# A change to a kernel

A Trainium2 kernel in raw Bass. Each change is traced through the code before it is run; then its result is given, and at the end why.

## The inputs

From the reference program:

~~~python
kernel_name = 'mk_conv_seq_d2_conv_nchw256_7ca1c2'
~~~

The reference program's inputs, by name, type and shape:

~~~text
x: float32 [4, 256, 64, 64]
L0_conv_w1: float32 [16, 256]
L0_conv_b1: float32 [16]
L1_conv_weights: float32 [256, 256, 3, 3]
L1_conv_gamma: float32 [256]
L1_conv_beta: float32 [256]
~~~

## The kernel

This version passes the check below. Parts that the changes do not touch are left out, as marked.

~~~python
from contextlib import ExitStack
import numpy as np
import concourse.bass as bass
from concourse import mybir
F32 = mybir.dt.float32
F32R = mybir.dt.float32r
BF16 = mybir.dt.bfloat16
I16 = mybir.dt.int16
ALU = mybir.AluOpType
ACT = mybir.ActivationFunctionType
AX = mybir.AxisListType
ds = bass.ds
NB, C, H, W = 4, 256, 64, 64
N = H * W
CT = C // 128
KF = 16
KE = 3 * KF
KS = KE + 2
S0 = 64
MT = N // 128
QC = 512
QT = QC // 128
CH = N // QC
NT = NB * CH
GM = 2
# ... lines 26 to 32 stand in the diff
XP = 6
XB = 3
XG = MT // 4
DEN = 10.0
EPS = 1e-5
TAPS = 9
PW = W + 2
UR = 16
UN = H // UR
UP = UR // 2
VK = 4
VLEN = VK * CT * UP * PW
PADLEN = CT * (UR + 2) * PW
# ... lines 46 to 49 left out
def load_x2(sp, x2d, b, to, sems):
    view = x2d.rearrange("(b t p n) -> b t p n", t=CT, p=128, n=N)
    per = UR * W
    for k in range(UN):
        for c in range(CT):
            sp.dma_start(to[:, c, k * per:(k + 1) * per], view[b, c, :, k * per:(k + 1) * per]
                         ).then_inc(sems[k], 16)
def sign_unit(nc, act, b, u, r, r_in, due, pads, signed, tiles=range(CT)):
    lo, hi = max(u * UR - 1, 0), min((u + 1) * UR + 1, H)
    for k in range(lo // UR, (hi - 1) // UR + 1):
        act.wait_ge(r_in[k], due)
    row = lo - (u * UR - 1)
    for c in tiles:
        nc.scalar.activation(pads[u % 2][:, c, row:row + hi - lo, 1:1 + W],
                             r[:, c, lo * W:hi * W].rearrange("p (h w) -> p h w", w=W),
                             ACT.Sign).then_inc(signed, 1)
def transform_unit(nc, pad, v, v_done):
    d = [pad[:, :, k:k + 2 * UP - 1:2, :] for k in range(4)]
    nc.gpsimd.tensor_tensor(v[:, 0], d[0], d[2], ALU.subtract)
# ... lines 69 to 75 stand in the diff
    V = [v_view(An), v_view(Bn)]
    sw = [xn[:, c, TAPS * C:TAPS * C * 3 // 2].bitcast(BF16).rearrange("p (t o) -> p t o", o=C) for c in range(CT)]
    with ExitStack() as ctx:
        def sb(name, shape, dt):
            return ctx.enter_context(nc.sbuf_tensor(name, shape, dt))
        def ps(name, shape, dt=F32):
            return ctx.enter_context(nc.psum_tensor(name, shape, dt))
        def sem(name):
            return ctx.enter_context(nc.semaphore(name))
        T = [T0, sb("T1", [128, N], F32R)]
        U = [sb(f"U{k}", [128, QC], F32R) for k in range(2)]
        xh = sb("xh", [128, MT, C], F32R)
        xl = sb("xl", [128, MT, C], F32R)
        P = sb("P", [128, 2, GW], F32)
        Ph = sb("Ph", [128, RP, GW], F32R)
        Pl = sb("Pl", [128, RP, GW], F32R)
# ... lines 92 to 124 stand in the diff
        fp_done = sem("fp_done")
        f1_done = sem("f1_done")
        t_done = sem("t_done")
# ... lines 128 to 134 stand in the diff
        negm_done = sem("negm_done")
        dd_done = sem("dd_done")
# ... lines 137 to 155 stand in the diff
        xh_done = sem("xh_done")
        xl_done = sem("xl_done")
        outer_done = sem("outer_done")
        inner_done = sem("inner_done")
        PA = G * (NT - 2)
        steps = [divmod(n, G) for n in range(-LAG, NG)]
        xb = x.rearrange("(b t p n) -> b p t n", t=CT, p=128, n=N)
        def projected(t, g):
            b, q = divmod(t, CH)
            if t >= 0 and b < NB - 1 and 1 <= q <= 4 and g in (5, 12):
                return (b + 1) * SL + (q - 1) * 2 + (g == 12)
            return None
        def split_at(t, g):
            b, q = divmod(t, CH)
            if t < 0 or q not in (0, CH - 1):
                return None
            n = g + (G if q == 0 else 0) - 3
            nxt = b if q == 0 else b + 1
            if n % 3 or not 0 <= n // 3 < XG or not 0 < nxt < NB:
                return None
            return nxt * XG + n // 3
        block = ctx.enter_context(nc.Block())
        @block.sync
        def _(sp):
            def load_piece(s):
                if s >= XP:
                    sp.wait_ge(f_filled, s - XP + 1)
                b, sl = divmod(s, SL)
                sp.dma_start(xp[s % XP], xb[b, :, :, sl * 512:(sl + 1) * 512]).then_inc(xp_in[s % XP], 16)
            def load_xt(m):
                if m >= XB:
                    sp.wait_ge(xl_done, m - XB + 1)
                at = m * (4 * 128 * C)
                sp.dma_start(landed[m % XB].rearrange("p k c -> p (k c)"),
                             xt[at:at + 4 * 128 * C].rearrange("(p n) -> p n", p=128)).then_inc(xt_in[m % XB], 16)
            def load_res(t):
                b, q = divmod(t, CH)
                if t >= 2:
                    sp.wait_ge(x2_stored, 16 * (t - 1))
                sp.dma_start(xres[:, t % 2], xb[b, :, :, q * QC:(q + 1) * QC]).then_inc(xres_in[t % 2], 16)
            def scan_rows(t):
# ... lines 197 to 203 stand in the diff
                    sp.dma_start(U[t % 2][S0 + to * KF:S0 + (to + 1) * KF, :].bitcast(F32),
                                 T[b % 2][S0 + at * KF:S0 + (at + 1) * KF, s].bitcast(F32)).then_inc(us_in[t % 2], 16)
            def energy_rows(t):
                sp.wait_ge(us_in[t % 2], 48 * (t // 2 + 1))
                if t >= 2:
                    sp.wait_ge(e_done, G * (t - 1))
# ... lines 210 to 223 stand in the diff
                sp.dma_start(x2d.rearrange("(b t p n) -> b p t n", t=CT, p=128, n=N)[b, :, :, q * QC:(q + 1) * QC],
                             xres[:, t % 2]).then_inc(x2_stored, 16)
            sp.dma_start(w1s, w1r.rearrange("(t p) k -> p t k", p=128)).then_inc(w1_in, 16)
            load_piece(0)
            sp.dma_start(col[:], cols).then_inc(col_in, 16)
            for s in range(1, XP):
                load_piece(s)
            scan_rows(0)
# ... lines 232 to 238 stand in the diff
            for t in range(-1, NT):
                b, q = divmod(t, CH)
                for g in range(G):
                    if g == 1 and 0 <= t + 1 < NT:
                        energy_rows(t + 1)
                    if t == -1 and g in (2, 4, 6, 8):
# ... lines 245 to 252 stand in the diff
                        for s in range(2):
                            load_piece((b + 1) * SL + q * 2 + s)
                    if g == 9 and t + 3 < NT:
                        scan_rows(t + 3)
                    if g == 11 and 0 <= t + 1 < NT:
                        shift_rows(t + 1)
                    if t >= 0 and q == CH - 1 and b < NB - 1:
                        if g == 0:
                            for m in range(XB):
                                load_xt((b + 1) * XG + m)
                        if g in (6, 8, 12, 14):
                            load_xt((b + 1) * XG + {6: 3, 8: 4, 12: 5, 14: 6}[g])
                    if t > 0 and q == 0 and g == 2:
                        load_xt(b * XG + XG - 1)
                    if t == NT - 3 and g == 13:
                        for c in range(CT):
                            sp.dma_start(xn[:, c, 0:TAPS * C], wt[c]).then_inc(w_in, 16)
                    if t == NT - 2 and g == 4:
                        sp.wait_ge(w_signed, CT)
                        for c in range(CT):
                            sp.dma_start(xn[:, c, 0:TAPS * C], wn[c]).then_inc(w_in, 16)
# ... lines 274 to 280 stand in the diff
        def _(pe):
            held = [None]
            def project(s, bank):
                pe.wait_ge(xp_in[s % XP], 16 * (s // XP + 1))
                for c in range(CT):
                    mm = pe.matmul(bank[:, 0:512], w1s[:, c, :], xp[s % XP][:, c, :], start=c == 0, stop=c == CT - 1)
                mm.then_inc(f_filled, 1)
            def energy(e, k):
                t, g = divmod(e, G)
                b = t // CH
# ... lines 291 to 308 stand in the diff
                e, u = n + 2, n + LAG
                b = t // CH
                if u < G and u % 4 == 0:
# ... lines 312 to 318 stand in the diff
                    if held[0]:
                        pe.wait_ge(*held[0])
# ... lines 321 to 345 stand in the diff
                    else:
                        pe.wait_ge(p_done, n + 1)
                    pe.wait_ge(xl_done, b * XG + g // 2 + 1)
# ... lines 349 to 381 stand in the diff
                        held[0] = (fp_done, projected(t, g) + 1)
        @block.scalar
        def _(act):
            def exps(e):
                act.wait_ge(e_done, e + 1)
                if e >= 2:
                    act.wait_ge(pl_done, e - 1)
                mm = nc.scalar.activation(P[:, e % 2, :], ee[:], ACT.Exp)
# ... lines 390 to 402 stand in the diff
                    act.wait_ge(t_done, s - 1)
                nc.scalar.activation(Fp[s % 2][0:S0 + KE, :], bank[0:S0 + KE, 0:512], ACT.Identity,
                                     bias=col[0:S0 + KE, 0:1]).then_inc(fp_done, 1)
            act.wait_ge(col_in, 16)
            for t, g in steps:
                n = t * G + g
# ... lines 409 to 435 stand in the diff
                    nc.scalar.activation(sw[c].rearrange("p t o -> p (t o)"), xn[:, c, 0:TAPS * C],
                                         ACT.Sign).then_inc(w_signed, 1)
                if t == NT - 1 and g in (4, 6, 8, 10):
# ... lines 439 to 444 stand in the diff
                b, sl = divmod(s, SL)
                dve.wait_ge(fp_done, s + 1)
                if s >= 2:
                    dve.wait_ge(t_done, s - 1)
                if b >= 2:
                    dve.wait_ge(e_done, (b - 1) * CH * G)
                rows = slice(0, S0 + KE)
                nc.vector.tensor_copy(f1[s % 2][rows, :].bitcast(F32R), Fp[s % 2][rows, :]).then_inc(f1_done, 1)
                dve.wait_ge(f1_done, s + 1)
# ... lines 454 to 463 stand in the diff
                    dve.wait_ge(ph_done, e + 1)
# ... lines 465 to 512 stand in the diff
                    dve.wait_ge(w_signed, c + 1)
                    dve.wait_ge(xl_done, NB * XG)
                    nc.vector.tensor_copy(wk[:, c, 0, :, :], rows[0])
                    nc.vector.tensor_copy(wk[:, c, 3, :, :], rows[2])
                    nc.vector.tensor_tensor(wk[:, c, 1, :, :], rows[0], rows[2], ALU.add).then_inc(outer_done, 1)
                if part == 1:
                    dve.wait_ge(outer_done, c + 1)
                    nc.vector.tensor_tensor(wk[:, c, 2, :, :], wk[:, c, 1, :, :], rows[1],
                                            ALU.subtract).then_inc(inner_done, 1)
                if part == 2:
                    dve.wait_ge(inner_done, c + 1)
                    last = nc.vector.tensor_tensor(wk[:, c, 1, :, :], wk[:, c, 1, :, :], rows[1], ALU.add)
# ... lines 525 to 531 stand in the diff
                if u < G and u % 4 == 0:
# ... lines 533 to 547 stand in the diff
                    row_sum(t + 1)
                if projected(t, g) is not None:
                    make_t(projected(t, g))
                if t == NT - 2 and 3 <= g < 3 + 3 * CT:
                    make_weights(*divmod(g - 3, 3))
                if t == NT - 2 and g in (12, 13):
                    dve.wait_ge(w_in, 16 * 2 * CT)
# ... lines 555 to 582 stand in the diff
            for t, g in steps:
                n = t * G + g
                e = n + 2
                if 0 <= e < PA:
                    round_p(e)
                if 0 <= e < 4:
                    lower_x(4 + e)
                if g in (0, 1) and t >= 1:
                    add_x(t - 1, g)
                if split_at(t, g) is not None:
                    lower_x(split_at(t, g))
                if t == NT - 2 and g == 4:
                    pool.wait_ge(f_filled, NB * SL)
                    for k in range(2):
                        nc.gpsimd.memset((fw, tab)[k][:], 0.0).then_inc(pad_zero, 1)
                if t == NT - 1 and g in (8, 12):
# ... lines 599 to 601 left out
            for c in range(CT):
                add_x(NT - 1, c)
def convolution(nc, gb, x2d, out, shared):
# ... lines 605 to 607 left out
    xn, An, Bn, fw, tab, wk, al, sems = shared
# ... lines 609 to 614 left out
    with ExitStack() as ctx:
        def sb(name, shape, dt):
            return ctx.enter_context(nc.sbuf_tensor(name, shape, dt))
        def sem(name):
            return ctx.enter_context(nc.semaphore(name))
        xr = [xn, sb("xr1", [128, CT, N], F32), sb("xr2", [128, CT, N], F32)]
        Y = sb("Y", [128, CT, NB * N], I16)
# ... lines 622 to 630 left out
        pm = [[ctx.enter_context(nc.psum_tensor(f"pm{o}_{k}", [128, UP * W], F32)) for k in range(VK)]
              for o in range(CT)]
        g_in = sem("g_in")
        r_in = [r0_in] + [[sem(f"r_in{slot}_{k}") for k in range(UN)] for slot in (1, 2)]
# ... lines 635 to 659 left out
        def _(sp):
            sp.dma_start(g2[:], gb).then_inc(g_in, 16)
            load_x2(sp, x2d, 1, xr[1], r_in[1])
            load_x2(sp, x2d, 2, xr[2], r_in[2])
            sp.wait_ge(signed, CT * UN)
            sp.wait_ge(x2_stored, 16 * NT)
            load_x2(sp, x2d, 3, xr[0], r_in[0])
            view = x2d.rearrange("(b t p n) -> b t p n", t=CT, p=128, n=N)
            for h, home in enumerate(homes):
                c, k = divmod(h, UN)
# ... lines 670 to 676 left out
            for n, (b, c, k, r) in enumerate(pieces()):
# ... lines 678 to 682 left out
        def _(pool):
            nc.gpsimd.memset(none[:], 0.0).then_inc(none_done, 1)
            pool.wait_ge(none_done, 1)
            def unit(U, u, edges):
                pool.wait_ge(m_filled, (U - 1) * (VK * CT))
                if u == 0:
                    nc.gpsimd.tensor_tensor(pads[0][:, :, 0:1, :], none[:], none[:], ALU.add).then_inc(edge_done, 1)
                    pool.wait_ge(edge_done, edges)
                if u == UN - 1:
                    nc.gpsimd.tensor_tensor(pads[1][:, :, UR + 1:UR + 2, :], none[:], none[:],
                                            ALU.add).then_inc(edge_done, 1)
                    pool.wait_ge(edge_done, edges)
                pool.wait_ge(signed, U * CT + CT)
# ... lines 696 to 702 left out
        def _(act):
            for U in range(NB * UN):
                if U + 2 < NB * UN:
                    b, u = divmod(U + 2, UN)
                    act.wait_ge(v_done, U + 1)
                    sign_unit(nc, act, b, u, xr[SLOT[b]], r_in[SLOT[b]], 64 if b == 3 else 32, pads, signed)
                for o in range(CT):
                    n = U * CT + o
                    act.wait_ge(m_filled, VK * n + 1)
                    nc.scalar.copy(m1[:, o, :], pm[o][1][:]).then_inc(m1_done, 1)
            act.wait_ge(root_in, 1)
            nc.scalar.activation(SM(3), SM(2), ACT.Sqrt, bias=eps[:]).then_inc(root_done, 1)
            act.wait_ge(coef_done, 2)
            for b, c, k, r in pieces():
                if b:
                    act.wait_ge(r_in[SLOT[b]][k], 64 if b == 3 else 32)
                else:
                    act.wait_ge(home_in, 16 * len(homes))
                nc.scalar.activation(r, r, ACT.Identity, bias=sm[:, 9, c:c + 1]).then_inc(shift_added, 1)
        @block.tensor
        def _(pe):
            pe.wait_ge(wk_done, 1)
            with pe.Fori(0, NB * UN // 2) as h:
                for u in range(2):
                    pe.wait_ge(v_done, h * 2 + (u + 1))
                    for o in range(CT):
                        pe.wait_ge(y_done, h * (2 * CT) + (u * CT + o + 1))
                        for k in ORDER:
                            for c in range(CT):
                                for dx in range(3):
                                    mm = pe.matmul(pm[o][k][:], wk[:, c, k, dx, o * 128:(o + 1) * 128],
                                                   V[u][:, k, c, :, dx:dx + W],
                                                   start=c == 0 and dx == 0, stop=c == CT - 1 and dx == 2)
                            mm.then_inc(m_filled, 1)
        @block.vector
        def _(dve):
# ... lines 739 to 746 left out
            then(nc.vector.tensor_scalar(SM(0), al[:], 1.0 / (C * TAPS), None, ALU.mult))
            then(nc.vector.tensor_tensor(SM(1), SM(0), SM(0), ALU.mult))
            then(nc.vector.tensor_tensor(SM(5), SM(0), g2[:, 0:2], ALU.mult))
            with dve.Fori(0, NB * UN // 2) as h:
                for u in range(2):
                    for o in range(CT):
                        n = u * CT + o
                        y = Y[:, o, ds(h * (2 * PIECE) + u * PIECE, PIECE)]
                        rows = y.rearrange("p (r two w) -> p r two w", two=2, w=W)
                        dve.wait_ge(m1_done, h * (2 * CT) + (n + 1))
                        dve.wait_ge(m_filled, h * (2 * CT * VK) + (n * VK + 2))
                        nc.vector.tensor_tensor(plus[:], pm[o][2][:], m1[:, o, :], ALU.add).then_inc(half_done, 1)
                        nc.vector.tensor_tensor(minus[:], m1[:, o, :], pm[o][2][:],
                                                ALU.subtract).then_inc(half_done, 1)
                        dve.wait_ge(half_done, h * (4 * CT) + (2 * n + 2))
                        dve.wait_ge(m_filled, h * (2 * CT * VK) + (n * VK + 3))
                        nc.vector.scalar_tensor_tensor(
                            rows[:, :, 0, :], plus[:].rearrange("p (r w) -> p r w", w=W), 0.5,
                            pm[o][0][:].rearrange("p (r w) -> p r w", w=W), ALU.mult, ALU.add)
                        dve.wait_ge(m_filled, h * (2 * CT * VK) + (n * VK + 4))
                        nc.vector.scalar_tensor_tensor(
                            rows[:, :, 1, :], minus[:].rearrange("p (r w) -> p r w", w=W), 0.5,
                            pm[o][3][:].rearrange("p (r w) -> p r w", w=W), ALU.mult, ALU.subtract
# ... lines 770 to 774 left out
                                               ).then_inc(stats_done, 1)
            dve.wait_ge(stats_done, NB * UN * CT * 2)
            for c in range(CT):
                nc.vector.bn_aggr(mv[:, c, :], st[:, c, :, :].rearrange("p a s -> p (a s)")).then_inc(aggregated, 1)
            dve.wait_ge(aggregated, CT)
            nc.vector.tensor_tensor(SM(2), SM(1), mv[:, :, 1], ALU.mult).then_inc(root_in, 1)
            dve.wait_ge(root_done, 1)
            then(nc.vector.reciprocal(SM(4), SM(3)))
            then(nc.vector.tensor_tensor(SM(7), SM(5), SM(4), ALU.mult))
            then(nc.vector.tensor_tensor(SM(8), SM(7), mv[:, :, 0], ALU.mult))
            nc.vector.tensor_tensor(SM(9), g2[:, 2:4], SM(8), ALU.subtract).then_inc(coef_done, 2)
            for n, (b, c, k, r) in enumerate(pieces()):
# ... lines 787 to 793 stand in the diff
        def sem(name):
            return ctx.enter_context(nc.semaphore(name))
        with nc.sbuf_tensor("T0", [128, N], F32R) as T0:
            pass
        xn = sb("xn", [128, CT, N], F32)
        An = sb("An", [128, VLEN], BF16)
        Bn = sb("Bn", [128, VLEN], BF16)
        fw = sb("fw", [128, PADLEN // 2], F32)
        tab = sb("tab", [128, PADLEN // 2], F32)
        wk = sb("wk", [128, CT, VK, 3, C], BF16)
        al = sb("al", [128, CT], F32)
        sems = (sem("w_in"), sem("w_signed"), sem("wk_done"), sem("al_done"),
# ... lines 806 to 812 stand in the diff
    from concourse.bass_utils import run_bass_kernel_spmd as run
    f32 = np.float32
    w1, b1, w = (np.asarray(a) for a in (L0_conv_w1, L0_conv_b1, L1_conv_weights))
    w1r = np.zeros((C, 128), f32)
    cols = np.zeros((128, 2), f32)
    for base in (0, S0):
        for r, low in enumerate((0, 1, 0)):
            rows = slice(base + r * KF, base + (r + 1) * KF)
            w1r[:, rows] = w1.T
            cols[rows, 0] = b1
            cols[rows, 1] = -1.0 if low else 0.0
        cols[base + KE:base + KS, 0] = 1.0
    gb = np.concatenate([np.asarray(a).reshape(CT, 128).T for a in (L1_conv_gamma, L1_conv_beta)], axis=1)
# ... lines 826 to 838 stand in the diff
    return run(nc, [arrays], core_ids=[0]).results[0]["out"].reshape(NB, C, H, W)
~~~

## The check

Each version is built for the chip and then run in the instruction-level simulator with its race detector on. The run must end, and the outputs must be finite and agree with the reference within bounds. A version can fail by a data race, a semaphore race, a deadlock, NaN or inf, wrong values, a read of memory that it has not written, or a refusal by the build. The simulator fills memory that was never written with NaN and refuses most reads of bytes that still belong to an earlier tile. The race detector takes semaphore waits and drains, with what follows from them, as order. Queue order serves between TensorE's matmuls and transposes, except in the row-tile case below; on another engine it does not order a compute instruction's write after an earlier compute instruction's read, whatever the distance. It also counts as data races, when nothing orders them, two engines on one PSUM bank and 32-partition quadrant, reads included; two matmuls from different row tiles of one tiling mode into one bank and quadrant; and two Pool instructions in which different Q7 cores both read or both write the same 16 partitions, the cores being counted from each operand's start partition. A wait on an engine's compute instruction covers its earlier compute instructions. Most reads of SBUF or PSUM bytes last written under another tensor's name are refused, padding included.

## Change 1, to the kernel above

~~~diff
--- before.py
+++ after.py
@@ -26,7 +26,7 @@
 G = MT // GM
 NG = NT * G
 GW = GM * QC
-UM = N // GW
+SU = 2 * G
 LAG = 24
 RP = 3
 SL = N // 512
@@ -69,7 +69,7 @@
     nc.gpsimd.tensor_tensor(v[:, 1], d[1], d[2], ALU.add)
     nc.gpsimd.tensor_tensor(v[:, 2], d[2], d[1], ALU.subtract)
     nc.gpsimd.tensor_tensor(v[:, 3], d[1], d[3], ALU.subtract).then_inc(v_done, 1)
-def attention(nc, x, xt, w1r, cols, ident, wn, wt, x2d, T0, shared):
+def attention(nc, x, xt, w1r, cols, wn, wt, rd, x2d, T0, shared):
     xn, An, Bn, fw, tab, wk, al, sems = shared
     w_in, w_signed, wk_done, al_done, r0_in, pad_zero, signed, v_done, x2_stored = sems
     pads = [pad_view(fw), pad_view(tab)]
@@ -92,33 +92,32 @@
         xres = sb("xres", [128, 2, CT, QC], F32)
         tc = sb("tc", [128, CT, QC], F32)
         R = sb("R", [128, QC], F32)
-        ones = sb("ones", [2, 128], F32R)
-        rdrow = sb("rdrow", [2, QC], F32R)
-        row_h = sb("row_h", [2 * QT, 128], F32R)
-        row_l = sb("row_l", [2 * QT, 128], F32R)
-        nb = sb("nb", [128, 2, G], F32)
-        bsum = sb("bsum", [128, 2, G], F32)
-        dd = sb("dd", [128, G], F32)
-        wg = sb("wg", [128, G], F32)
-        wd = sb("wd", [128, G], F32)
+        tb = sb("tb", [128, CT, QC], F32)
+        sr = sb("sr", [128, 32], F32)
+        sh = sb("sh", [128, QT], F32R)
+        rows_t = sb("rows_t", [128, 32], F32)
+        nb = sb("nb", [128, 2, SU], F32)
+        bsum = sb("bsum", [128, 2, SU], F32)
+        dd = sb("dd", [128, SU], F32)
+        wg = sb("wg", [128, SU], F32)
+        wd = sb("wd", [128, SU], F32)
+        negm = sb("negm", [128, QT], F32)
         den = sb("den", [128, QT], F32)
         col = sb("col", [128, 2], F32)
         Fp = [xn[:, 1, k * 512:(k + 1) * 512] for k in range(2)]
         f1 = [xn[:, 1, (2 + k) * 512:(3 + k) * 512] for k in range(2)]
         w1s = xn[:, 1, 2048:2048 + CT * 128].rearrange("p (c k) -> p c k", c=CT)
-        idf = xn[:, 1, 3456:3584]
-        stp = xn[:, 1, 3584:3712]
         xp = [t[:, k * 2048:(k + 1) * 2048].bitcast(F32).rearrange("p (c n) -> p c n", c=CT)
               for t in (An, Bn) for k in range(2)]
         xp += [t[:, 0:1024].rearrange("p (c n) -> p c n", c=CT) for t in (fw, tab)]
         landed = [wk[:, :, :, :, :].rearrange("p c k x o -> p (c k x o)")[
             :, m * 8 * C:(m + 1) * 8 * C].bitcast(F32).rearrange("p (k c) -> p k c", k=4) for m in range(XB)]
-        acc = [ps(f"acc_{c}", [128, QC]) for c in range(CT)]
+        acc_t = [ps(f"acct_{c}", [128, QC]) for c in range(CT)]
+        acc_b = [ps(f"accb_{c}", [128, QC]) for c in range(CT)]
         ee = ps("ee", [128, GW])
-        sc = [ps(f"sc_{k}", [128, GW]) for k in range(2)]
+        sc = [ps(f"sc_{k}", [128, 512]) for k in range(2)]
         w1_in = sem("w1_in")
         col_in = sem("col_in")
-        idf_in = sem("idf_in")
         fill_done = sem("fill_done")
         xp_in = [sem(f"xp_in{k}") for k in range(XP)]
         f_filled = sem("f_filled")
@@ -128,7 +127,6 @@
         us_in = [sem(f"us_in{k}") for k in range(2)]
         ue_in = [sem(f"ue_in{k}") for k in range(2)]
         row_in = sem("row_in")
-        rd_in = sem("rd_in")
         s_done = sem("s_done")
         nmax_done = sem("nmax_done")
         bsum_done = sem("bsum_done")
@@ -137,19 +135,21 @@
         wg_done = sem("wg_done")
         wd_done = sem("wd_done")
         den_done = sem("den_done")
+        shift_h = sem("shift_h")
         stat_done = sem("stat_done")
-        tr_done = sem("tr_done")
-        rowh_done = sem("rowh_done")
         row_done = sem("row_done")
-        r_filled = sem("r_filled")
-        r_copied = sem("r_copied")
+        rd_out = sem("rd_out")
+        r_in = sem("r_in")
+        top_done = sem("top_done")
+        bot_done = sem("bot_done")
+        scaled = sem("scaled")
+        joined = sem("joined")
         e_done = sem("e_done")
         p_done = sem("p_done")
         ph_done = sem("ph_done")
         pl_done = sem("pl_done")
         acc_done = sem("acc_done")
         av_done = sem("av_done")
-        evac_done = sem("evac_done")
         xres_in = [sem(f"xres_in{k}") for k in range(2)]
         x2_done = sem("x2_done")
         xt_in = [sem(f"xt_in{m}") for m in range(XB)]
@@ -197,7 +197,7 @@
                 b, q = divmod(t, CH)
                 sp.wait_ge(t_done, b * SL + q + 1)
                 if t >= 2:
-                    sp.wait_ge(s_done, G * (t - 1))
+                    sp.wait_ge(s_done, SU * (t - 1))
                     sp.wait_ge(ue_in[t % 2], 16 * (t // 2))
                 s = slice(q * QC, (q + 1) * QC)
                 for to, at in ((0, 0), (1, 2), (2, 1)):
@@ -210,14 +210,20 @@
                 sp.dma_start(U[t % 2][0:KE, :].bitcast(F32), U[t % 2][S0:S0 + KE, :].bitcast(F32)).then_inc(ue_in[t % 2], 16)
             def shift_rows(t):
                 sp.wait_ge(row_done, t + 1)
-                for k, src in enumerate((row_h, row_l)):
-                    sp.dma_start(U[t % 2][KE + k:KE + k + 1, :].bitcast(F32).rearrange("k (i c) -> k i c", i=QT),
-                                 src[0:QT, :].bitcast(F32)).then_inc(row_in, 16)
+                for j in range(4):
+                    sp.dma_start(U[t % 2][KE:KS, :].bitcast(F32).rearrange("k (i c) -> k i c", i=QT)[
+                        :, :, j * 32:(j + 1) * 32], rows_t[j * 32:j * 32 + 2 * QT, :]).then_inc(row_in, 16)
                 if t >= 1:
-                    sp.wait_ge(r_filled, t)
-                for k, src in enumerate((row_h, row_l)):
-                    sp.dma_start(rdrow[k:k + 1, :].bitcast(F32).rearrange("k (i c) -> k i c", i=QT),
-                                 src[QT:2 * QT, :].bitcast(F32)).then_inc(rd_in, 16)
+                    sp.wait_ge(r_in, 16 * t)
+                for j in range(4):
+                    sp.dma_start(rd.rearrange("(i c) -> i c", i=QT)[:, j * 32:(j + 1) * 32],
+                                 rows_t[j * 32 + 2 * QT:j * 32 + 3 * QT, :]).then_inc(rd_out, 16)
+            def load_r(t):
+                sp.wait_ge(rd_out, 64 * (t + 1))
+                if t >= 1:
+                    sp.wait_ge(top_done, CT * t)
+                    sp.wait_ge(scaled, CT * t)
+                sp.dma_start(R[:], rd.rearrange("(o n) -> o n", o=1).to_broadcast([128, QC])).then_inc(r_in, 16)
             def store_x2(t):
                 b, q = divmod(t, CH)
                 sp.wait_ge(x2_done, CT * (t + 1))
@@ -232,7 +238,6 @@
             for s in range(XP, SL):
                 load_piece(s)
             scan_rows(1)
-            sp.dma_start(idf, ident).then_inc(idf_in, 16)
             for m in range(XB):
                 load_xt(m)
             load_res(0)
@@ -245,8 +250,10 @@
                         load_xt(XB + g // 2 - 1)
                     if t == 0 and g == 4:
                         load_xt(XG - 1)
-                    if g == 3 and t >= 1:
+                    if g == 4 and t >= 1:
                         store_x2(t - 1)
+                    if g == 4 and t >= 0:
+                        load_r(t)
                     if g == 5 and 0 <= t < NT - 1:
                         load_res(t + 1)
                     if g == 6 and t >= 0 and q < 4 and b < NB - 1:
@@ -274,7 +281,7 @@
                     if t == NT - 2 and g == 15:
                         sp.wait_ge(al_done, CT)
                         sp.wait_ge(wk_done, 1)
-                        sp.wait_ge(tr_done, NT)
+                        sp.wait_ge(row_in, 64 * NT)
                         load_x2(sp, x2d, 0, xn, r0_in)
             store_x2(NT - 1)
         @block.tensor
@@ -291,18 +298,20 @@
                 m = g * GM + k
                 return pe.matmul(ee[:, k * QC:(k + 1) * QC], T[b % 2][0:KS, m * 128:(m + 1) * 128],
                                  U[t % 2][0:KS, :], start=True, stop=True)
-            def scan(n, k):
-                t, u = divmod(n, G)
-                b = t // CH
-                j, i = divmod(u, QT)
-                at = j * GW + k * 512
-                return pe.matmul(sc[n % 2][:, k * 512:(k + 1) * 512], U[t % 2][S0:S0 + KE, i * 128:(i + 1) * 128],
-                                 T[b % 2][S0:S0 + KE, at:at + 512], start=True, stop=True)
-            def attend(t, g, c, k, w, p, first, last):
-                m = g * GM + k
+            def scan(v):
+                t, w = divmod(v, SU)
+                j, i = divmod(w, QT)
+                if v >= 2:
+                    pe.wait_ge(bsum_done, v - 1)
+                pe.matmul(sc[v % 2][:], U[t % 2][S0:S0 + KE, i * 128:(i + 1) * 128],
+                          T[t // CH % 2][S0:S0 + KE, j * 512:(j + 1) * 512], start=True, stop=True).then_inc(s_done, 1)
+            def attend(t, g, c, i, half):
+                k, w, p = ((0, xh, Ph), (0, xl, Ph), (1, xh, Ph), (1, xl, Ph), (0, xh, Pl), (1, xh, Pl))[i]
                 s = (t * G + g) % RP
-                return pe.matmul(acc[c][:], w[:, m, c * 128:(c + 1) * 128], p[:, s, k * QC:(k + 1) * QC],
-                                 start=first, stop=last)
+                rows = slice(half * 64, (half + 1) * 64)
+                to = (acc_t, acc_b)[half][c]
+                return pe.matmul(to[:], w[rows, g * GM + k, c * 128:(c + 1) * 128], p[rows, s, k * QC:(k + 1) * QC],
+                                 start=g == 0 and i == 0, stop=g == G - 1 and i == 5)
             pe.wait_ge(w1_in, 16)
             for t, g in steps:
                 n = t * G + g
@@ -312,7 +321,7 @@
                     for s in (u // 2, u // 2 + 1):
                         if s >= 2:
                             pe.wait_ge(fp_done, s - 1)
-                        project(s, acc[s % 2])
+                        project(s, acc_t[s % 2])
                 if 0 <= e < NG:
                     if e > 0:
                         pe.wait_ge(p_done, e)
@@ -321,25 +330,20 @@
                         held[0] = None
                     if e % G == 0:
                         pe.wait_ge(ue_in[e // G % 2], 16 * (e // G // 2 + 1))
-                        pe.wait_ge(row_in, 32 * (e // G + 1))
+                        pe.wait_ge(row_in, 64 * (e // G + 1))
                 if u < NG:
-                    if u >= 2:
-                        pe.wait_ge(bsum_done, u - 1)
                     if u % G == 0:
                         pe.wait_ge(us_in[u // G % 2], 48 * (u // G // 2 + 1))
                     if u < G and u % 4 == 0:
                         pe.wait_ge(t_done, u // 2 + 2)
                     elif u % (G * CH) == 0:
                         pe.wait_ge(t_done, (u // (G * CH) + 1) * SL)
-                for k in range(GM):
-                    if 0 <= e < NG:
-                        mm = energy(e, k)
-                        if k == GM - 1:
-                            mm.then_inc(e_done, 1)
-                    if u < NG:
-                        mm = scan(u, k)
-                        if k == GM - 1:
-                            mm.then_inc(s_done, 1)
+                if 0 <= e < NG:
+                    energy(e, 0)
+                if u < NG:
+                    scan(2 * u)
+                if 0 <= e < NG:
+                    energy(e, 1).then_inc(e_done, 1)
                 if n >= 0:
                     if n < PA:
                         pe.wait_ge(ph_done, n + 1)
@@ -349,33 +353,23 @@
                 for c in range(CT):
                     if n >= 0:
                         if g == 0 and t > 0:
-                            pe.wait_ge(evac_done, CT * (t - 1) + c + 1)
+                            pe.wait_ge(top_done, CT * (t - 1) + c + 1)
+                            pe.wait_ge(bot_done, CT * (t - 1) + c + 1)
                         if n == 0 and c == 0:
                             pe.wait_ge(fp_done, SL)
-                        for k in range(GM):
-                            attend(t, g, c, k, xh, Ph, g == 0 and k == 0, False)
-                            attend(t, g, c, k, xl, Ph, False, False)
-                        if c == 0:
-                            pe.wait_ge(pl_done, n + 1)
-                        for k in range(GM):
-                            mm = attend(t, g, c, k, xh, Pl, False, g == G - 1 and k == GM - 1)
-                        if c == 0 and g == G - 1:
-                            mm.then_inc(acc_done, 1)
-                        if c == CT - 1:
-                            mm.then_inc(av_done, 1)
-                    if c == 0 and g == 3 and t >= 0:
-                        pe.wait_ge(rd_in, 32 * (t + 1))
-                        pe.wait_ge(p_done, e + 1)
-                        pe.wait_ge(fill_done, 2)
-                        pe.matmul(ee[:, 0:QC], ones[:, :], rdrow[:, :], start=True, stop=True).then_inc(r_filled, 1)
-                        held[0] = (r_copied, t + 1)
-                    if c == 0 and g == 10 and 0 <= t + 1 < NT:
-                        pe.wait_ge(stat_done, t + 2)
-                        if 0 <= e:
-                            pe.wait_ge(p_done, e + 1)
-                        pe.wait_ge(idf_in, 16)
-                        pe.transpose(ee[:, 0:128], stp, idf).then_inc(tr_done, 1)
-                        held[0] = (row_done, t + 2)
+                        for i in range(6):
+                            if c == 0 and i == 4:
+                                pe.wait_ge(pl_done, n + 1)
+                            bot = attend(t, g, c, i, 1)
+                            top = attend(t, g, c, i, 0)
+                            if i == 5 and c == 0 and g == G - 1:
+                                bot.then_inc(acc_done, 1)
+                                top.then_inc(acc_done, 1)
+                            if i == 5 and c == CT - 1:
+                                bot.then_inc(av_done, 1)
+                                top.then_inc(av_done, 1)
+                    if c == 0 and u < NG:
+                        scan(2 * u + 1)
                     if c == 0 and projected(t, g) is not None:
                         pe.wait_ge(p_done, e + 1)
                         project(projected(t, g), ee)
@@ -390,13 +384,21 @@
                 if e < PA:
                     mm.then_inc(p_done, 1)
                 else:
-                    act.wait_ge(av_done, e - RP + 1)
+                    act.wait_ge(av_done, 2 * (e - RP + 1))
                     nc.scalar.activation(Ph[:, e % RP, :], ee[:], ACT.Exp).then_inc(p_done, 1)
-            def block_sum(n):
-                t, u = divmod(n, G)
-                act.wait_ge(nmax_done, n + 1)
-                nc.scalar.activation(sc[n % 2][:], sc[n % 2][:], ACT.Exp, bias=nb[:, t % 2, u:u + 1],
-                                     accum_out=bsum[:, t % 2, u:u + 1]).then_inc(bsum_done, 1)
+            def block_sum(v):
+                t, w = divmod(v, SU)
+                act.wait_ge(nmax_done, v + 1)
+                nc.scalar.activation(sc[v % 2][:], sc[v % 2][:], ACT.Exp, bias=nb[:, t % 2, w:w + 1],
+                                     accum_out=bsum[:, t % 2, w:w + 1]).then_inc(bsum_done, 1)
+            def copy_bottom(t, c):
+                if c == 0:
+                    act.wait_ge(acc_done, 2 * (t + 1))
+                else:
+                    act.wait_ge(av_done, 2 * G * (t + 1))
+                if t > 0:
+                    act.wait_ge(x2_done, CT * (t - 1) + c + 1)
+                nc.scalar.copy(tb[:, c, :], acc_b[c][:]).then_inc(bot_done, 1)
             def copy_f(s, bank):
                 act.wait_ge(f_filled, s + 1)
                 if s >= 2:
@@ -409,27 +411,22 @@
                 e, u = n + 2, n + LAG
                 if u < G and u % 4 == 0:
                     for s in (u // 2, u // 2 + 1):
-                        copy_f(s, acc[s % 2])
+                        copy_f(s, acc_t[s % 2])
+                if g == 0 and t >= 1:
+                    copy_bottom(t - 1, 1)
                 if 0 <= e < NG:
                     exps(e)
-                if g == 3 and t >= 0:
-                    act.wait_ge(r_filled, t + 1)
-                    if t > 0:
-                        act.wait_ge(evac_done, CT * t)
-                    nc.scalar.copy(R[:], ee[:, 0:QC]).then_inc(r_copied, 1)
                 if u < NG:
-                    block_sum(u)
-                if g == 8 and 0 <= t + 1 < NT:
+                    block_sum(2 * u)
+                if g == G - 1 and t >= 0:
+                    copy_bottom(t, 0)
+                if u < NG:
+                    block_sum(2 * u + 1)
+                if g == 9 and 0 <= t + 1 < NT:
                     act.wait_ge(dd_done, t + 2)
                     nc.scalar.activation(wg[:], dd[:], ACT.Exp).then_inc(wg_done, 1)
                 if projected(t, g) is not None:
                     copy_f(projected(t, g), ee)
-                m = split_at(t, g)
-                if m is not None:
-                    b, k = divmod(m, XG)
-                    act.wait_ge(xt_in[m % XB], 16 * (m // XB + 1))
-                    act.wait_ge(av_done, (b * CH - 1) * G + 2 * k + 2)
-                    nc.scalar.copy(xh[:, k * 4:(k + 1) * 4, :], landed[m % XB]).then_inc(xh_done, 1)
                 if t == NT - 2 and g in (0, 2):
                     c = g // 2
                     act.wait_ge(w_in, 16 * CT)
@@ -439,6 +436,7 @@
                     k, c = divmod(g // 2 - 2, CT)
                     act.wait_ge(pad_zero, 2)
                     sign_unit(nc, act, 0, k, xn, r0_in, 32, pads, signed, (c,))
+            copy_bottom(NT - 1, 1)
         @block.vector
         def _(dve):
             def make_t(s):
@@ -454,10 +452,10 @@
                 nc.vector.scalar_tensor_tensor(T[b % 2][rows, sl * 512:(sl + 1) * 512], f1[s % 2][rows, :],
                                                col[rows, 1:2], Fp[s % 2][rows, :], ALU.mult, ALU.add
                                                ).then_inc(t_done, 1)
-            def block_max(n):
-                t, u = divmod(n, G)
-                dve.wait_ge(s_done, n + 1)
-                nc.vector.tensor_reduce(nb[:, t % 2, u:u + 1], sc[n % 2][:], AX.X, ALU.max,
+            def block_max(v):
+                t, w = divmod(v, SU)
+                dve.wait_ge(s_done, v + 1)
+                nc.vector.tensor_reduce(nb[:, t % 2, w:w + 1], sc[v % 2][:], AX.X, ALU.max,
                                         negate=True).then_inc(nmax_done, 1)
             def lower(e):
                 if e < PA:
@@ -465,48 +463,50 @@
                 else:
                     dve.wait_ge(p_done, e + 1)
                 if e >= RP:
-                    dve.wait_ge(av_done, e - RP + 1)
+                    dve.wait_ge(av_done, 2 * (e - RP + 1))
                 nc.vector.tensor_tensor(Pl[:, e % RP, :], P[:, e % 2, :], Ph[:, e % RP, :].bitcast(F32),
                                         ALU.subtract).then_inc(pl_done, 1)
-            def evacuate(t, c):
-                dve.wait_ge(r_copied, t + 1)
+            def scale_top(t, c):
+                dve.wait_ge(r_in, 16 * (t + 1))
                 if c == 0:
-                    dve.wait_ge(acc_done, t + 1)
+                    dve.wait_ge(acc_done, 2 * (t + 1))
                 else:
-                    dve.wait_ge(av_done, G * (t + 1))
+                    dve.wait_ge(av_done, 2 * G * (t + 1))
                 if t > 0:
-                    dve.wait_ge(x2_done, CT * (t - 1) + c + 1)
-                nc.vector.tensor_tensor(tc[:, c, :], acc[c][:], R[:], ALU.mult).then_inc(evac_done, 1)
+                    dve.wait_ge(joined, CT * (t - 1) + c + 1)
+                nc.vector.tensor_tensor(tc[:, c, :], acc_t[c][:], R[:], ALU.mult).then_inc(top_done, 1)
             def row_max(t):
-                dve.wait_ge(nmax_done, G * (t + 1))
+                dve.wait_ge(nmax_done, SU * (t + 1))
                 if t > 0:
-                    dve.wait_ge(tr_done, t)
-                nc.vector.tensor_reduce(stp[:, 0:QT], nb[:, t % 2, :].rearrange("p (j i) -> p i j", i=QT), AX.X,
+                    dve.wait_ge(stat_done, t)
+                nc.vector.tensor_reduce(negm[:], nb[:, t % 2, :].rearrange("p (j i) -> p i j", i=QT), AX.X,
                                         ALU.min).then_inc(negm_done, 1)
                 dve.wait_ge(negm_done, t + 1)
-                for j in range(UM):
-                    last = nc.vector.tensor_tensor(dd[:, j * QT:(j + 1) * QT], stp[:, 0:QT],
+                nc.vector.tensor_copy(sh[:], negm[:]).then_inc(shift_h, 1)
+                for j in range(SL):
+                    last = nc.vector.tensor_tensor(dd[:, j * QT:(j + 1) * QT], negm[:],
                                                    nb[:, t % 2, j * QT:(j + 1) * QT], ALU.subtract)
                 last.then_inc(dd_done, 1)
             def row_sum(t):
                 dve.wait_ge(wg_done, t + 1)
-                dve.wait_ge(bsum_done, G * (t + 1))
+                dve.wait_ge(bsum_done, SU * (t + 1))
                 nc.vector.scalar_tensor_tensor(wd[:], wg[:], DEN, bsum[:, t % 2, :], ALU.mult, ALU.mult
                                                ).then_inc(wd_done, 1)
+                if t > 0:
+                    dve.wait_ge(row_done, t)
+                dve.wait_ge(shift_h, t + 1)
+                nc.vector.tensor_copy(sr[:, 0:QT], sh[:].bitcast(F32))
+                nc.vector.tensor_tensor(sr[:, QT:2 * QT], negm[:], sh[:].bitcast(F32), ALU.subtract)
                 dve.wait_ge(wd_done, t + 1)
                 nc.vector.tensor_reduce(den[:], wd[:].rearrange("p (j i) -> p i j", i=QT), AX.X,
                                         ALU.add).then_inc(den_done, 1)
                 dve.wait_ge(den_done, t + 1)
-                nc.vector.reciprocal(stp[:, QT:2 * QT], den[:]).then_inc(stat_done, 1)
-            def split_row(t):
-                dve.wait_ge(tr_done, t + 1)
+                nc.vector.reciprocal(sr[:, 2 * QT:3 * QT], den[:]).then_inc(stat_done, 1)
+                dve.wait_ge(stat_done, t + 1)
                 if t > 0:
-                    dve.wait_ge(row_in, 32 * t)
-                    dve.wait_ge(rd_in, 32 * t)
-                nc.vector.tensor_copy(row_h[:, :], ee[0:2 * QT, 0:128]).then_inc(rowh_done, 1)
-                dve.wait_ge(rowh_done, t + 1)
-                nc.vector.tensor_tensor(row_l[:, :], ee[0:2 * QT, 0:128], row_h[:, :].bitcast(F32),
-                                        ALU.subtract).then_inc(row_done, 1)
+                    dve.wait_ge(row_in, 64 * t)
+                    dve.wait_ge(rd_out, 64 * t)
+                nc.vector.transpose(rows_t[:], sr[:]).then_inc(row_done, 1)
             def make_weights(c, part):
                 rows = [sw[c][:, 3 * k:3 * k + 3, :] for k in range(3)]
                 if part == 0:
@@ -525,7 +525,7 @@
                     if c == CT - 1:
                         last.then_inc(wk_done, 1)
             dve.wait_ge(col_in, 16)
-            dve.wait_ge(fill_done, 2)
+            dve.wait_ge(fill_done, 1)
             for t, g in steps:
                 n = t * G + g
                 e, u = n + 2, n + LAG
@@ -533,15 +533,15 @@
                     for s in (u // 2, u // 2 + 1):
                         make_t(s)
                 if g == 0 and t >= 1:
-                    evacuate(t - 1, 1)
+                    scale_top(t - 1, 1)
                 if u < NG:
-                    block_max(u)
-                if g == 10 and 0 <= t + 1 < NT:
-                    split_row(t + 1)
+                    block_max(2 * u)
+                if 0 <= e - 1 < NG:
+                    lower(e - 1)
                 if g == G - 1 and t >= 0:
-                    evacuate(t, 0)
-                if 0 <= e < NG:
-                    lower(e)
+                    scale_top(t, 0)
+                if u < NG:
+                    block_max(2 * u + 1)
                 if g == 8 and 0 <= t + 1 < NT:
                     row_max(t + 1)
                 if g == 9 and 0 <= t + 1 < NT:
@@ -555,28 +555,35 @@
                     c = g - 12
                     nc.vector.tensor_reduce(al[:, c:c + 1], xn[:, c, 0:TAPS * C], AX.X, ALU.add,
                                             apply_absolute_value=True).then_inc(al_done, 1)
-            evacuate(NT - 1, 1)
+            scale_top(NT - 1, 1)
         @block.gpsimd
         def _(pool):
-            nc.gpsimd.memset(ones[:].bitcast(F32), 1.0).then_inc(fill_done, 1)
-            nc.gpsimd.memset(stp, 0.0).then_inc(fill_done, 1)
+            nc.gpsimd.memset(sr[:], 0.0).then_inc(fill_done, 1)
             def lower_x(m):
                 k = slice(m % XG * 4, (m % XG + 1) * 4)
-                if m < XG:
-                    pool.wait_ge(xt_in[m % XB], 16 * (m // XB + 1))
-                    nc.gpsimd.tensor_copy(xh[:, k, :], landed[m % XB]).then_inc(xh_done, 1)
+                pool.wait_ge(xt_in[m % XB], 16 * (m // XB + 1))
+                if m >= XG:
+                    b, r = divmod(m, XG)
+                    pool.wait_ge(av_done, 2 * ((b * CH - 1) * G + 2 * r + 2))
+                nc.gpsimd.tensor_copy(xh[:, k, :], landed[m % XB]).then_inc(xh_done, 1)
                 pool.wait_ge(xh_done, m + 1)
                 nc.gpsimd.tensor_tensor(xl[:, k, :], landed[m % XB], xh[:, k, :].bitcast(F32),
                                         ALU.subtract).then_inc(xl_done, 1)
             def round_p(e):
                 pool.wait_ge(p_done, e + 1)
                 if e >= RP:
-                    pool.wait_ge(av_done, e - RP + 1)
+                    pool.wait_ge(av_done, 2 * (e - RP + 1))
                 nc.gpsimd.tensor_copy(Ph[:, e % RP, :], P[:, e % 2, :]).then_inc(ph_done, 1)
             def add_x(t, c):
-                pool.wait_ge(evac_done, CT * t + c + 1)
+                d = CT * t + c + 1
+                pool.wait_ge(bot_done, d)
+                nc.gpsimd.tensor_tensor(tb[:, c, :], tb[:, c, :], R[:], ALU.mult).then_inc(scaled, 1)
+                pool.wait_ge(scaled, d)
+                pool.wait_ge(top_done, d)
+                nc.gpsimd.tensor_tensor(tb[:, c, :], tb[:, c, :], tc[:, c, :], ALU.add).then_inc(joined, 1)
+                pool.wait_ge(joined, d)
                 pool.wait_ge(xres_in[t % 2], 16 * (t // 2 + 1))
-                nc.gpsimd.tensor_tensor(xres[:, t % 2, c, :], tc[:, c, :], xres[:, t % 2, c, :],
+                nc.gpsimd.tensor_tensor(xres[:, t % 2, c, :], tb[:, c, :], xres[:, t % 2, c, :],
                                         ALU.add).then_inc(x2_done, 1)
             for m in range(4):
                 lower_x(m)
@@ -787,7 +794,7 @@
                 dve.wait_ge(shift_added, n + 1)
                 nc.vector.scalar_tensor_tensor(r, Y[:, c, b * N + k * PIECE:b * N + (k + 1) * PIECE],
                                                sm[:, 7, c:c + 1], r, ALU.mult, ALU.add).then_inc(r_done, 1)
-def build(nc, x, xt, w1r, cols, ident, wn, wt, gb, x2d, out):
+def build(nc, x, xt, w1r, cols, wn, wt, gb, rd, x2d, out):
     with ExitStack() as ctx:
         def sb(name, shape, dt):
             return ctx.enter_context(nc.sbuf_tensor(name, shape, dt))
@@ -806,7 +813,7 @@
                 [sem(f"r_in0_{k}") for k in range(UN)], sem("pad_zero"), sem("signed"), sem("v_done"),
                 sem("x2_stored"))
         shared = (xn, An, Bn, fw, tab, wk, al, sems)
-        attention(nc, x, xt, w1r, cols, ident, wn, wt, x2d, T0, shared)
+        attention(nc, x, xt, w1r, cols, wn, wt, rd, x2d, T0, shared)
         convolution(nc, gb, x2d, out, shared)
 def kernel(x, L0_conv_w1, L0_conv_b1, L1_conv_weights, L1_conv_gamma, L1_conv_beta):
     import concourse.bacc as bacc
@@ -826,13 +833,14 @@
     arrays = {
         "x": np.ascontiguousarray(np.asarray(x).reshape(-1)),
         "xt": np.ascontiguousarray(np.asarray(x).reshape(NB, C, XG, 4, 128).transpose(0, 2, 4, 3, 1).reshape(-1)),
-        "w1r": w1r, "cols": cols, "ident": np.eye(128, dtype=f32),
+        "w1r": w1r, "cols": cols,
         "wn": np.ascontiguousarray(w.reshape(CT, 128, C * TAPS)),
         "wt": np.ascontiguousarray(w.reshape(C, CT, 128, TAPS).transpose(1, 2, 3, 0).reshape(CT, 128, TAPS * C)),
         "gb": np.ascontiguousarray(gb),
     }
     nc = bacc.Bacc("TRN2", target_bir_lowering=False, num_devices=1)
     args = [nc.dram_tensor(n, a.shape, F32, kind="ExternalInput").ap() for n, a in arrays.items()]
+    args.append(nc.dram_tensor("rd", (QC,), F32, kind="Internal").ap())
     args.append(nc.dram_tensor("x2", (NB * C * N,), F32, kind="Internal").ap())
     args.append(nc.dram_tensor("out", (NB, C, N), F32, kind="ExternalOutput").ap())
     build(nc, *args)
~~~

### Trace

1. Hunks in order.
 - Constants: `UM` goes, `SU = 2 * G` = 32 (MT=32, G=16, QT=4, CH=8, NT=32, NG=512, GW=1024).
 - Buffers: `ones`, `rdrow`, `row_h`, `row_l`, `idf`, `stp` go; `tb`, `sr`, `sh`, `rows_t`, `negm` come; `nb`, `bsum`, `dd`, `wg`, `wd` are 32 wide.
 - PSUM: `acc` becomes `acc_t`, `acc_b`; `sc` is one bank each.
 - Semaphores: `idf_in`, `rd_in`, `tr_done`, `rowh_done`, `r_filled`, `r_copied`, `evac_done` go; `shift_h`, `rd_out`, `r_in`, `top_done`, `bot_done`, `scaled`, `joined` come.
 - SP: `shift_rows` by four DMAs each, `load_r` broadcast from DRAM `rd`, store at g 4.
 - PE: `scan(v)`, `attend` by 64-row halves. ACT: `copy_bottom`, no xh split. DVE: `scale_top`, 32x32 transpose, `lower(e - 1)`. Pool: `add_x` in three, `lower_x` does all copies.
 - build/kernel: `ident` out, `rd` in.

2. PSUM space: acc_t 2 banks, acc_b 2, ee 2 (1024 fp32), sc 2. The total is 8 of 8. Before it was 2+2+4 = 8. SBUF: `tb` adds 4096 bytes; `ones` 512, `rdrow` 2048, and the two rows 1024 go; small ones add about 1 KiB. Growth is about 1.5 KiB.

3. Row tiles. `attend` uses rows 0:64 into acc_t[c] and 64:128 into acc_b[c], different banks, so two row tiles never share a bank there. `project` writes acc_t[s%2] with K=128, and `scan` reads U at S0=64 with KE=48 rows, so row tile 64 into `sc`. `energy` reads rows 0:KS=50, row tile 0, into `ee`. `project(…, ee)` with full array into `ee` is ordered by `p_done`. `sc[v%2]` always comes from row 64. The banks stay apart.

4. Scan order and waits. scan(v) waits `bsum_done >= v-1`, that is block_sum(v-2) finished with the bank. block_sum waits nmax(v), and block_max waits s_done v+1. DVE reads, then ACT rewrites after nmax. Closed.
 Was `bsum`/`nb` slot reuse safe? nb[:, t%2] for t+2 written by block_max of v = 32(t+2), at step u=16(t+2), i.e. step (t, g=8) since LAG = 24. row_max(t+1) occurs at g=8 after block_max in that step. At step (t,8), u = 16t+32, so blocks of tile t+2 begin, parity t%2; row_max(t+1) reads the other parity. nb for tile t was read by row_max(t) at (t-1,8). Its completion: DVE later waits negm_done and shift_h, wd. The dd loop reads nb; dd_done is waited by ACT before wg, then DVE waits wg_done. Closed. ACT reads `nb` as bias in block_sum(tile t); DVE's row_sum(t) waits `bsum_done >= 32(t+1)`, which covers them. bsum tile t+2 is written by ACT after nmax of v, and DVE's read of bsum in row_sum(t) was followed by DVE waiting wd_done before that nmax. Closed.

5. row_max(t+1) at (t,8): needs nmax 32(t+2); last v of tile t+1 is 32(t+2)-1, u=16(t+2)-1, at step (t,7). Issued earlier. row_sum(t+1) at g=9 needs wg_done, ACT at g=9 after dd_done. ACT's g=9 waits before wg: block_sum of that step needs nmax, issued by DVE at g=9 before row_sum. ACT g==9 exps(e) needs e_done; fine.
 `wg`, `wd`, `dd` reuse: dd(t+1) rewrite after ACT read dd(t): DVE waited wg_done. wd rewritten after den_done wait. wg rewritten by ACT after dd_done(t+1), later than wd_done. Closed.
 `negm` rewritten after `stat_done >= t`, after the sr subtract. stat_done is an increment on a later DVE instruction, and a wait covers earlier ones. `sh` rewritten after the same wait. `shift_h` gating: sh read waits shift_h t+1.

6. `sr`: memset fully by Pool with `fill_done` 1, and DVE waits `fill_done` 1. It covers all 32 columns, 12 then written. Transpose fp32 [128,32] on the Vector engine transposes each 32x32 block: rows_t[32j+k, c] = sr[32j+c, k]. Row k = statistic column, c = position in the block. So column k (k = i for shift high, QT+i low, 2QT+i reciprocal), row index p=32j+c. shift_rows: destination U[KE:KS] as "k (i c)" → [2, 4, 32 slice], source rows j*32..j*32+8, [8,32]. Order of source: k*4+i, matching (k,i). The DMA shapes differ, [2,4,32] against [8,32], both 256 elements. Does the DMA accept unlike shapes? The old code went from src [4,128] to U[KE+k] [1,4,128], unlike too, so the builder balances shapes. The destination's dim 0 is the partition, later dims stay within the row. Source dim 0 is partitions. The low part (negm - sh) is rounded in F32 U bitcast; U is F32R and written by DMA, as before.

7. Does the float32r operand check complain that low row is not rounded? Before, `row_l` was F32R, so the rounded value went. Now sr is F32: the low remainder of negm after rounding. A matmul reading U as F32R rounds or truncates it; the effect is second order. The DMA into U is bitcast to F32 both ways, so the builder sees nothing different.

8. `rd`: DMA [4,32] from rows 8..11 to "(i c)" slice: rd[i*128 + j*32 + c]. Column i of query tile, p=32j+c. Right. R broadcast [128,512]. `to_broadcast` on a rearranged [1,512] AP.
 Waits: rd_out 64(t+1) before reading; next write waits r_in 16t. At shift_rows(t+1): `r_in >= 16(t+1)`, load_r(t) issued at (t,4), shift_rows(t+1) at (t,11). Closed. load_r(t) waits top_done and scaled CT*t, both increments for tile t-1: scale_top(t-1,1) at (t,0), scaled(t-1,1) in Pool at (t,1). Their needs: for scale_top, r_in for t-1, loaded at (t-1,4); for Pool's multiply, bot_done. No cycle. The last load_r(31) at (31,4) runs.

9. scale_top(t,0) at g=15: acc_done 2(t+1) set by PE at step (t,15) after c=0. Does PE reach that? PE at (t,15) needs energy e = (t+1,1) with p_done of e-1, `bsum_done` v-1 for v = 2u: block_sum(2u-2), prior step. Then ph_done n+1, xl_done, pl_done n+1: lower(n) is now `lower(e-1)` at e-1 = n+1, so lower(n) was issued at step n-1. DVE at step n: block_max(2u), lower(n+1), which needs ph_done n+2 (Pool round_p(e=n+2) is index e; ph_done e+1 with e=n+1 is n+2, issued at Pool step n-1) and av_done 2(n+1-3+1)=2(n-1), done at PE step n-2. Then scale_top waits PE step n c=0, then block_max(2u+1), which PE issues after c=0. Fine.
 ACT at (t,15): exps(e), block_sum(2u), copy_bottom(t,0), block_sum(2u+1). exps(e) waits `pl_done >= e-1`, e-1=n+1: lower(n), issued at DVE step n-1. Good. After the steps, does `lower` reach the last? e-1 < 512: last step n=511, e=513, e-1=512 excluded; at n=510, 511. All done.

10. P buffer: Pool round_p(e) reads P[e%2]; exps(e+2) overwrites after pl_done e+1, and lower waits ph_done. For e>=PA lower waits p_done. PA = 16*30 = 480; ACT writes Ph after av_done. Good.
 av_done counts 2 per step, bot and top; `2*(e-RP+1)` is all of them. Could partial counts mislead? PE completes matmuls in order. Closed.

11. acc reuse: at (t,0) PE waits top_done and bot_done CT*(t-1)+c+1. c=1's scale_top(t-1,1) at DVE (t,0) comes first on DVE; needs av_done 2G*t, PE step before. copy_bottom(t-1,1) at ACT (t,0) first. But bot_done order is c=0, c=1 as needed. copy_bottom waits x2_done CT*(t-1)+c+1 for previous tile: add_x(t-1,c) at Pool steps (t,0),(t,1); for copy_bottom(t,0) at (t,15), fine. scale_top(t,·) waits joined likewise.
 Pool add_x(t-1,0) at (t,0) waits bot, top; preceded by round_p(e=n+2) which waits ACT's p_done: ACT exps(n+2) after copy_bottom(t-1,1). Fine. add_x(t-1,1) at (t,1).

12. tb in place on Pool: elementwise, own partitions; ordered by `scaled`, `joined`. `R` read by Pool: it waits bot_done and, before the multiply, what orders it after load_r's DMA? Only `pool.wait_ge(bot_done, d)`; top_done comes later, after the `scaled` multiply. 
 Can another wait stand in for it? On middle tiles: at DVE (t,15), `scale_top(t, 0)` waits r_in, then `block_max(2u+1)` increments nmax_done, ACT's `block_sum(2u+1)` waits on that, ACT later runs `exps` at (t+1,0), and Pool's `round_p` waits its p_done before `add_x(t, 0)`. So R is ordered through `round_p`.

13. The same chain at the end. At (30,15): n=495, u=519, not below NG=512, so `block_max` and `block_sum` are gone. At (31,0): e=498, not below PA=480, so `round_p` is gone. Pool then goes to `add_x(30, 0)` with only `bot_done >= 61`. That comes from ACT `copy_bottom(30, 0)`, which waits `acc_done >= 62` and x2_done 59. PE's acc_done at n=495 rests on pl_done 496, `lower(495)`, issued at DVE step 494, before scale_top(30,0) waits `r_in >= 496`. Of DVE's increments, ACT's exps(497) also waits only pl_done 496. SP's own wait r_in 496 in shift_rows(31) follows the row_in DMAs, and its later issues are not waited for by Pool here. No wait on `r_in` ties R's DMA of tile 30, issued at SP (30,4), to Pool's read. Tile 31 has it again: `add_x(31, 0)` has bot_done 63 only, with `load_r(31)` signalled by r_in 512. This access is open. The wait on top_done, which would imply r_in, stands after the multiply.

14. Remaining places. The xh copy on Pool waits xt_in and av_done, and load_xt reuse waits xl_done; closed. The final xn reload waits `row_in >= 64*32`; f1 and Fp readers are long done by then, and nothing of the removed `stp` lies in xn. transpose's rows_t reuse waits row_in and rd_out 64t; closed.

15. Forecast: the counts, banks and queue orders hold, and no deadlock appears. Pool's multiply by R has no wait on r_in behind it on tiles 30 and 31. R would usually have landed, so values would be right, but the race detector should report DMA write against Pool read. A data race is expected.

Verdict before the run: it fails with a data race (chance of passing: 14 in 100).

### Result

The version failed with a data race.

~~~text
RaceCondition: Single-core race (core 0)
READ(R) without proper synchronization with prior op WRITE(R) that updates r_in to 480, but this READ only waited on r_in >= 464. The prior op is SDMA packets on HWDGE queue of SP (qSPDynamicHW) engines 0,1,2,3,4,5,6,7,8,9,10,11,12,13,14,15 (#521 on engine 0).
Prior Instruction I-984 :  SP DMACopy wait:S[scaled]>=58 out=[dt.float32@R_set:[[512, 128], [1, 512]]] in=[dt.float32@rd_set:[[0, 128], [1, 512]]] queue=qSPDynamicHW mode=Copy oob_is_err=True cce_op=AluOpType.bypass single_packet=False ant_dge_precooked=True  update:S[r_in]+=16
Current Instruction I-29831 :  PL TensorTensor wait:S[bot_done]>=59 out=[dt.float32@tb_set:[[1024, 128], [1, 512]]] in=[dt.float32@tb_set:[[1024, 128], [1, 512]], dt.float32@R_set:[[512, 128], [1, 512]]] op=AluOpType.mult  update:S[scaled]++1
~~~

## Trying a fix

Step 13 found this unordered read; it only starts one tile earlier. The read's `bot_done` 59 is `add_x(29, 0)`, the write's `r_in` 480 is `load_r(29)`. At (30,0) e is 482, past PA = 480, so `round_p` is already gone. Pool needs its own `r_in` wait.

~~~diff
--- before.py
+++ after.py
@@ -578,4 +578,5 @@
                 d = CT * t + c + 1
                 pool.wait_ge(bot_done, d)
+                pool.wait_ge(r_in, 16 * (t + 1))
                 nc.gpsimd.tensor_tensor(tb[:, c, :], tb[:, c, :], R[:], ALU.mult).then_inc(scaled, 1)
                 pool.wait_ge(scaled, d)
~~~

Every multiply by `R` now follows the full count of its own tile's load, tiles 29 to 31 included. `load_r(t)` needs only `scaled` and `top_done` of tile t-1, so no cycle arises, and `load_r(t + 1)` waits for both multiplies, so its increments follow the new wait. No space is added. The remaining risk is a later fault in the last tiles or the convolution, or wrong values, that the stop at tile 29 hid. Chance of passing: 84 in 100.

The patched version passed the check.

The run confirms that the wait on `r_in` orders Pool's multiplies after their loads, and no later fault shows; the patched version was not run on a chip. The patch cures the fault and gives up no part of the change: a multiply cannot rightly start before its `R` has landed. The forecast's "needs only `scaled` and `top_done`" is false: `load_r(t)` also waits `rd_out` for its own tile, whose DMAs do not depend on `add_x(t, c)`, so no cycle arises.

## Why change 1 failed

The rule that decides the case is the check's: waits, with what follows from them, give order. The Trainium skill's DMA page adds that only the full count of the completion semaphore shows that the data has landed. Before the change Pool did not read `R`: ACT filled it, and DVE waited `r_copied` before its multiply.

A chip could therefore multiply by a stale `R`; likely rare, as the load is issued at (29,4) (not run).

The trace in hindsight. Steps 12 and 13 decided it: `R` guarded through `round_p`, which stops at PA. The cause is right, the first tile is not.

Step 15, "on tiles 30 and 31": tile 29 is open, and comes first.

Step 11, "preceded by round_p(e=n+2)": untrue at (30,0) and (31,0), where e is 482 and 498.

Step 2, "about 1.5 KiB": 4096 + 736 − 3584 = 1248 bytes.

Step 6, "is rounded in F32 U bitcast": a bitcast rounds nothing. `sr` and `rows_t` are F32, so the remainder goes into `U` unrounded, as step 7 has it.

The pass of the patched version settles, for the simulator, the doubts on space, DMA shapes and F32R rounding in steps 2, 6 and 7.

To carry over. When a change gives an engine a new read of a DMA-filled buffer without its own wait on the DMA's semaphore, name the chain of waits that orders the read and check it on every trip, above all the first on which a conditional instruction in the chain is skipped.
